# A change to a kernel

A Trainium2 kernel in Tile. Each change is traced through the code before it is run; then its result is given, and at the end why.

## The inputs

From the reference program:

~~~python
kernel_name = 'mk_gnn_resnorm_d2_gnn_r32_086d25'
~~~

The reference program's inputs, by name, type and shape:

~~~text
x: float32 [3125, 256]
src: int32 [53125]
dst: int32 [53125]
edge_attr_32: float32 [53125, 32]
edge_type_3: int32 [53125]
L0_gnn_w1q: float32 [256, 256]
L0_gnn_b1q: float32 [256]
L0_gnn_w1k: float32 [256, 256]
L0_gnn_b1k: float32 [256]
L0_gnn_w1v: float32 [256, 256]
L0_gnn_b1v: float32 [256]
L0_gnn_w1s: float32 [256, 256]
L0_gnn_b1s: float32 [256]
L0_gnn_g1: float32 [256]
L0_gnn_be1: float32 [256]
L0_gnn_w2q: float32 [256, 256]
L0_gnn_b2q: float32 [256]
L0_gnn_w2k: float32 [256, 256]
L0_gnn_b2k: float32 [256]
L0_gnn_w2v: float32 [256, 256]
L0_gnn_b2v: float32 [256]
L0_gnn_w2s: float32 [256, 256]
L0_gnn_b2s: float32 [256]
L0_gnn_g2: float32 [256]
L0_gnn_be2: float32 [256]
L1_gnn_W: float32 [3, 3, 256, 256]
L1_gnn_root: float32 [3, 256, 256]
L1_gnn_bias: float32 [3, 256]
L1_gnn_nn_w: float32 [256, 32]
L1_gnn_nn_b: float32 [256]
~~~

## The kernel

This version passes the check below. Parts that the changes do not touch are left out, as marked.

~~~python
from contextlib import ExitStack
import concourse.bass as bass
import concourse.tile as tile
from concourse import mybir
from concourse.masks import make_identity
from concourse._compat import with_exitstack
F32 = mybir.dt.float32
BF16 = mybir.dt.bfloat16
F8 = mybir.dt.float8e4
I32 = mybir.dt.int32
AF = mybir.ActivationFunctionType
OP = mybir.AluOpType
AX = mybir.AxisListType
PSUM = bass.MemoryType.PSUM
DRAM = bass.MemoryType.DRAM
P = 128
N = 3125
NT = 25
NP = NT * P
NL = N - (NT - 1) * P
D = 256
H = 4
HD = D // H
HC = HD + 1
AC = H * HC
R = 3
E = 53125
T = 416
EP = T * P
TF = E // P
TR = E - TF * P
# ... lines 32 to 34 left out
KA = 98
KB = ND * R
PADDST = KA * ND - 1
DD = 32
PW = 36
G = 8
NG = T // G
CH = 8
NCH = T // CH
ZROW = EP
BIG = 1e30
EPS = 1e-5
FP = 64
PR = T // 2
Q4 = T // 4
# ... lines 50 to 56 stand in the diff
KW = D + 1
SLACK = 2
def last_group(i, rows):
# ... lines 60 to 65 stand in the diff
        if i == len(values) or values[i] != values[first]:
            yield first, i, values[first]
            first = i
def bc(ap, axis, n):
    a = ap.unsqueeze(axis)
    shape = list(a.shape)
    shape[axis] = n
    return a.to_broadcast(shape)
def rows_of(idx):
    return bass.IndirectOffsetOnAxis(ap=idx, axis=0)
def view(t, offset, ap):
    a = t[:] if not isinstance(t, bass.AP) else t
    return bass.AP(tensor=a.tensor, offset=a.offset + offset, ap=ap)
def floor42(V, sp, v, shape, name):
    qi = sp.tile(shape, I32, name=name + "_i")
# ... lines 81 to 84 left out
    V.scalar_tensor_tensor(m, q, -float(KN), v, op0=OP.mult, op1=OP.add)
    t = sp.tile(shape, F32, name=name + "_t")
    for op, d in ((OP.is_lt, 1.0), (OP.is_ge, -1.0)):
        edge = 0.0 if op == OP.is_lt else float(KN)
        V.tensor_single_scalar(t, m, edge, op=op)
# ... lines 90 to 93 left out
def gnn_kernel(ctx: ExitStack, tc: tile.TileContext, A, out):
    nc = tc.nc
    V, S, TE, GP, SY = nc.vector, nc.scalar, nc.tensor, nc.gpsimd, nc.sync
    const = ctx.enter_context(tc.tile_pool(name="look", bufs=1))
    dram = ctx.enter_context(tc.tile_pool(name="lookd", bufs=1, space=DRAM))
    pen_d = dram.tile([FP + EP + 2 * P], F32, name="pen_rows")
    ld_d = dram.tile([EP], F32, name="ld_rows")
    kv_1 = dram.tile([NP, KV], F32, name="kv_tab1")
    ident = const.tile([P, P], F32, name="identf")
    make_identity(nc, ident)
    ones = const.tile([P, P], F32, name="oness")
    V.memset(ones, 1.0)
    src_c = const.tile([P, T], I32, name="src_c")
    nr_c = const.tile([P, T], F32, name="nr_c")
# ... lines 108 to 114 stand in the diff
    k_high = const.tile([P, Q4], F32, name="k_high")
    flag = const.tile([1, 1], I32, name="flag")
    xT = const.tile([P, 2, NP], F32, name="xT")
    nnw = const.tile([P, D], F32, name="nnwf")
    L = dict(ident=ident, nnw=nnw, ones=ones, src_c=src_c, nr_c=nr_c, kr_c=kr_c, g_off=g_off, q_row=q_row, k_off=k_off,
             g_low=g_low, g_high=g_high, k_low=k_low, k_high=k_high, pen_d=pen_d, ld_d=ld_d, kv_1=kv_1, xT=xT)
    with tc.tile_pool(name="lk", bufs=1) as sp, tc.tile_pool(name="lkw", bufs=2) as wp, \
            tc.tile_pool(name="lkps", bufs=1, space=PSUM) as ps, \
            tc.tile_pool(name="lkps2", bufs=2, space=PSUM) as ps2:
        x = sp.tile([P, NT, D], F32, name="xf")
# ... lines 125 to 128 left out
        rows = {}
        for name in ("dst", "src", "edge_type_3"):
            t = sp.tile([RB, B, P], I32, name=name + "_r")
            if name == "dst":
                GP.iota(t[:, B - 1, :].rearrange("r (a c) -> r a c", c=32), pattern=[[1, 4], [0, 32]], base=N,
# ... lines 134 to 142 left out
        w, bias = kv_weights(tc, A, 1, sp)
# ... lines 144 to 148 left out
        V.tensor_copy(d, rows["dst"])
# ... lines 150 to 155 left out
        first, last = ends[:, 0, :], ends[:, 1, :]
# ... lines 157 to 165 left out
        V.tensor_tensor(v[:, :, :P - 1], d[:, :, :P - 1], d[:, :, 1:], op=OP.subtract)
        V.tensor_reduce(worst[:RB, 0:1], v[:, :, :P - 1], AX.XY, OP.max)
        c = sp.tile([64, T], F32, name="c64")
        V.tensor_tensor(c, halves[:, 0, :], halves[:, 1, :], op=OP.subtract)
        V.tensor_reduce(worst[:64, 1:2], c, AX.X, OP.max)
        V.tensor_tensor(c[:, :T - 1], halves[:, 1, :T - 1], halves[:, 0, 1:], op=OP.subtract)
# ... lines 172 to 174 left out
        TE.transpose(wt, worst, ident)
        w1 = sp.tile([3, 1], F32, name="w1")
        V.tensor_reduce(w1, wt, AX.X, OP.max)
        wu = ps.tile([P, T], F32, name="smallps")[:1, :3]
        TE.transpose(wu, w1, ident[:3, :3])
        bad = sp.tile([1, 6], F32, name="bad")
        V.tensor_reduce(bad[:, 0:1], wu, AX.X, OP.max)
        r1 = sp.tile([1, T], F32, name="r1")
        for i, (tiles, width) in enumerate(((2, W2), (4, KN), (G, P))):
            n = T // tiles
# ... lines 185 to 191 stand in the diff
        V.tensor_tensor(ahead, first[:, G::G], ahead, op=OP.subtract)
        V.tensor_reduce(bad[:, 5:6], ahead, AX.X, OP.max)
        need = sp.tile([1, NG - 1], F32, name="need")
        least = [max([0] + [(i + 1) * m for m in (KM, P) for i in range(NT) if last_group(i, m) <= g])
                 for g in range(NG - 1)]
        for a, b, m in runs(least):
            V.memset(need[:, a:b], float(m))
        V.tensor_tensor(need, need, first[:, G::G], op=OP.subtract)
        V.tensor_reduce(bad[:, 4:5], need, AX.X, OP.max)
        lim = sp.tile([1, PR], F32, name="lim")
        for a, b, m in runs([query_blocks(g) for g in range(NG)]):
            V.memset(lim[:, 4 * a:4 * b], float(m * P - W2 if m < NT else BIG))
        V.tensor_tensor(lim, first[:, ::2], lim, op=OP.subtract)
# ... lines 205 to 227 left out
        _, dm = floor42(V, sp, d.rearrange("r b c -> r (b c)"), [RB, B * P], "d42")
# ... lines 229 to 232 left out
        V.tensor_copy(s_f, rows["src"])
        nr = sp.tile([RB, B, P], F32, name="nr")
        V.tensor_single_scalar(rows["dst"], rows["dst"], P - 1, op=OP.bitwise_and)
        V.tensor_copy(nr, rows["dst"])
        for col, u in ((src_c, s_f), (nr_c, nr), (kr_c, kr)):
# ... lines 238 to 240 left out
            V.tensor_copy(col, t)
        pid = sp.tile([P, 1], F32, name="pid")
        GP.iota(pid, pattern=[[0, 1]], base=0, channel_multiplier=1, allow_small_or_imprecise_dtypes=True)
        V.tensor_copy(q_row, first[:, ::2])
        ni = sp.tile([1, NG], I32, name="ni")
        V.tensor_single_scalar(ni, q_row[:, ::4], 7, op=OP.logical_shift_right)
        nf = sp.tile([1, NG], F32, name="nf")
        V.tensor_copy(nf, ni)
        V.tensor_scalar(g_off, nf, float(AC), None, op0=OP.mult)
# ... lines 250 to 256 stand in the diff
            t = sp.tile([P, 1], F32, name=f"pt{m}")
            for e in range(m, P, m):
                V.tensor_single_scalar(t, pid, float(e), op=OP.is_ge)
                V.scalar_tensor_tensor(pm, t, -float(m), pm, op0=OP.mult, op1=OP.add)
            b = ps.tile([P, T], F32, name="smallps")
            TE.matmul(b[:, :n], ones[:1, :], u, start=True, stop=True)
            V.tensor_scalar(low, b[:, :n], pm, None, op0=OP.is_le)
            V.tensor_scalar(high, low, -1.0, 1.0, op0=OP.mult, op1=OP.add)
        raw = sp.tile([P, 2, DD], F32, name="nnw_raw")
        SY.dma_start(raw, A["L1_gnn_nn_w"].rearrange("(k p) d -> p k d", p=P))
        t = ps2.tile([P, T], F32, name="colf")[:DD, :D]
        for k in range(2):
            TE.transpose(t[:, k * P:(k + 1) * P], raw[:, k, :], ident)
        for k in (0, 64):
            S.copy(nnw[k:k + DD, :], t)
            SY.dma_start(nnw[k + DD:k + DD + 1, :], A["L1_gnn_nn_b"].unsqueeze(0))
        for i in range(0, NT, 2):
# ... lines 274 to 281 left out
            st = wp.tile([P, 2, KV], F32, name="kvs")
            store_keys_values(tc, i, n, bias, pj, st, kv_1)
    go = nc.values_load(flag, min_val=0, max_val=1,
                        skip_runtime_bounds_check_because="the result of a comparison")
# ... lines 286 to 289 left out
def kv_weights(tc, A, n, sp):
    SY = tc.nc.sync
    w = sp.tile([P, 2, 2 * D], F32, name="wkv")
    bias = sp.tile([P, 2 * D], F32, name="bkv")
# ... lines 294 to 302 left out
def store_keys_values(tc, i, n, bias, pj, st, table):
    V, SY = tc.nc.vector, tc.nc.sync
    V.tensor_tensor(st[:, :n, :D], pj[:, :n, :D], bc(bias[:, :D], 1, n), op=OP.add)
    for u in range(n):
        v4 = st[:, u, D:].rearrange("p (h c) -> p h c", h=H)
        V.tensor_tensor(v4[:, :, :HD], pj[:, u, D:].rearrange("p (h c) -> p h c", h=H),
                        bias[:, D:].rearrange("p (h c) -> p h c", h=H), op=OP.add)
    V.memset(st[:, :n, D:].rearrange("p t (h c) -> p t h c", h=H)[:, :, :, HD:], 1.0)
    SY.dma_start(table[i * P:(i + n) * P, :].rearrange("(i p) c -> p i c", p=P), st[:, :n, :])
@with_exitstack
def sorted_edges(ctx: ExitStack, tc: tile.TileContext, A, out, L):
    nc = tc.nc
    V, S, TE, GP, SY = nc.vector, nc.scalar, nc.tensor, nc.gpsimd, nc.sync
    ident = L["ident"]
    def gather(dst, table, idx):
        return GP.indirect_dma_start(out=dst, out_offset=None, in_=table, in_offset=rows_of(idx))
    const = ctx.enter_context(tc.tile_pool(name="sc", bufs=1))
    dram = ctx.enter_context(tc.tile_pool(name="sd", bufs=1, space=DRAM))
    iota = const.tile([P, P], F32, name="iotas")
# ... lines 322 to 336 stand in the diff
    ident, iota, dram, gather, xT = L["ident"], L["iota"], L["dram"], L["gather"], L["xT"]
    scale = HD ** -0.5
    with tc.tile_pool(name="a1", bufs=1) as one, tc.tile_pool(name="kvf", bufs=6) as kp, \
            tc.tile_pool(name="a3", bufs=3) as sp, tc.tile_pool(name="a2", bufs=2) as sp2, \
            tc.tile_pool(name="qdp", bufs=2, space=PSUM) as qps, \
            tc.tile_pool(name="a1p", bufs=1, space=PSUM) as ps1, tc.manual_schedule():
        acc = one.tile([P, (NT + 1) * AC], F32, name="accf")
        al = one.tile([P, T + 2, H], F32, name="alf")
        stats = one.tile([P, 2, NT, 6], F32, name="bnst")
        neg = one.tile([G * H, G * H], F32, name="negi")
        soft = ps1.tile([P, 512], F32, name="soft")
        node = ps1.tile([P, 2, P], F32, name="nodeps")
        part = ps1.tile([P, 2, P], F32, name="partps")
        alt_p = soft[:G * H, :3 * P].rearrange("r (s e) -> r s e", s=3)
        less_p = soft[:, 3 * P:3 * P + G * H]
# ... lines 352 to 358 stand in the diff
            qw = sp.tile([P, D], F32, name="qw")
            _, at = nc.values_load_multi_w_load_instructions(
                L["q_row"][:, g * 4:g * 4 + 4], engines=[SY.engine], min_val=0, max_val=N + 3,
                skip_runtime_bounds_check_because="a pair's first dst: a node, or one of the padding's")
            for a in range(4):
                SY.dma_start(qw[a * W2:(a + 1) * W2, :], q_tab[bass.ds(at[a], W2), :])
            lds[g], qws[g] = ldb, qw
        def penalties(g):
            pn = sp.tile([G * H, 2 * P + 1], F32, name="pn")
            SY.dma_start(pn, view(L["pen_d"], g * G * P, [[P, G], [0, H], [1, 2 * P + 1]]))
            pns[g] = pn
        def rows(g, table):
            kv = kp.tile([P, G, KV], F32, name="kvg")
            for j in range(G):
                gather(kv[:, j, :], table[:, :], L["src_c"][:, g * G + j:g * G + j + 1])
            kvs[g] = kv
        def windows(g):
            oht = sp2.tile([P, 2, P], F32, name="oht")
            V.tensor_scalar(oht.rearrange("p k e -> p (k e)"), lds.pop(g), L["wid"], None, op0=OP.is_equal)
# ... lines 378 to 390 left out
        def turn(g):
            for s in range(3):
                TE.transpose(alt_p[:, s, :], al[:, g * G + s:g * G + s + G, :].rearrange("p t h -> p (t h)"), ident)
# ... lines 394 to 423 left out
        def add(g):
            if g % 4 == 0:
                tos[g // 4] = nc.values_load_multi_w_load_instructions(
                    L["g_off"][:, g:g + 4], engines=[V.engine], min_val=0, max_val=(NT - 1) * AC,
                    skip_runtime_bounds_check_because="the block of a group's first dst, at most that of the padding's")[1]
            po = pos.pop(g)
            for m, e in ((L["g_low"], 0), (L["g_high"], AC)):
                c = acc[:, bass.ds(tos[g // 4][g % 4] + e, AC)]
                V.scalar_tensor_tensor(c, po, m[:, g:g + 1], c, op0=OP.mult, op1=OP.add)
# ... lines 433 to 439 left out
        def finish(i):
            blk = slice(i * P, (i + 1) * P)
            q = {}
            def divide():
                a = acc[:, i * AC:(i + 1) * AC].rearrange("p (h c) -> p h c", h=H)
                rd = sp2.tile([P, H], F32, name="rdf")
                V.tensor_single_scalar(rd, a[:, :, HD], 1e-30, op=OP.max)
                V.reciprocal(rd, rd)
                q["a"] = sp2.tile([P, D], F32, name="naf")
                V.tensor_tensor(q["a"].rearrange("p (h c) -> p h c", h=H), a[:, :, :HD], bc(rd, 2, HD), op=OP.mult)
            def skip(p):
                for c in range(2):
                    for k in range(2):
                        TE.matmul(p[:, c, :], wqs[:, k, D + c * P:D + (c + 1) * P], xT[:, k, blk],
                                  start=(k == 0), stop=False)
                    TE.matmul(p[:, c, :], q["a"][:, c * P:(c + 1) * P], ident, start=False, stop=True)
            def keep(p):
                for c in range(2):
                    S.activation(xT[:, c, blk], p[:, c, :], AF.Identity, bias=cols[:, 0, c:c + 1])
            def stat():
                e = P if i < NT - 1 else NL
# ... lines 461 to 484 stand in the diff
                V.bn_aggr(mv[:, c, :], stats[:, c].rearrange("p i s -> p (i s)"))
            sc = one.tile([P, 2, 2], F32, name=f"sc{n}")
            S.activation(sc[:, 0, :], mv[:, :, 1], AF.Sqrt, bias=L["eps"])
            V.reciprocal(sc[:, 0, :], sc[:, 0, :])
            V.tensor_mul(sc[:, 0, :], sc[:, 0, :], cols[:, 1, :])
            V.tensor_mul(sc[:, 1, :], mv[:, :, 0], sc[:, 0, :])
            V.tensor_sub(sc[:, 1, :], cols[:, 2, :], sc[:, 1, :])
            return sc
        def normalise(sc, a, b):
            for c in range(2):
                y = xT[:, c, a:b]
                S.activation(y, y, AF.Identity, scale=sc[:, 0, c:c + 1], bias=sc[:, 1, c:c + 1])
                V.scalar_tensor_tensor(y, y, 0.1, y, op0=OP.mult, op1=OP.max)
        GP.iota(iota, pattern=[[1, P]], base=0, channel_multiplier=0, allow_small_or_imprecise_dtypes=True)
        for k in range(P // W2):
            GP.iota(L["wid"][k * W2:(k + 1) * W2, :], pattern=[[0, 1]], base=0, channel_multiplier=1,
# ... lines 501 to 503 left out
        for n in (1, 2):
# ... lines 505 to 515 left out
            else:
                w2, bias2 = kv_next
                kv_tab = dram.tile([NP, KV], F32, name="kv_tab2")
                normalise(sc, 0, 2 * P)
                for i in range(0, NT, 2):
                    m = min(2, NT - i)
                    pj = qps.tile([P, 2, 2, D], F32, name="qdf").rearrange("p a k c -> p a (k c)")
                    keys_values(tc, xT, i, m, w2, pj)
                    if i + 2 < NT:
                        normalise(sc, (i + 2) * P, min(i + 4, NT) * P)
                    if i % 8 == 0:
                        st = kp.tile([P, G, KV], F32, name="kvg")
                    store_keys_values(tc, i, m, bias2, pj, st[:, i % 8:i % 8 + m], kv_tab)
                    V.memset(acc[:, i * AC:(i + 2) * AC], 0.0)
            for g in range(2):
                rows(g, kv_tab)
            for i in range(QB):
                project_queries(i)
            for g in range(3):
                loads(n, g)
# ... lines 536 to 544 stand in the diff
                    loads(n, it + 3)
# ... lines 546 to 553 stand in the diff
                if it < NG:
                    queries(it, 1)
                    logits(it, 0)
                if 0 <= it - 4 < NG:
                    sums(it - 4)
                if 0 <= it - 2 < NG:
                    maxima(it - 2)
                if 0 <= it - 1 < NG:
                    turn(it - 1)
                if it < NG:
                    logits(it, 1)
                if 0 <= it - 2 < NG:
                    weigh(it - 2, G if it < NG else 4)
                if 0 <= it - 3 < NG:
                    nodes_of(it - 3)
                if 0 <= it - 4 < NG:
                    add(it - 4)
# ... lines 571 to 579 stand in the diff
                    keeps.append(lambda keep=keep: keep(part))
                    stat.append(f)
                elif i < NT:
                    project_queries(i)
                    i += 1
                while done < NT and it - 4 == last_group(done, P):
                    ready.append(finish(done))
                    ready[-1][0]()
                    done += 1
                if it + 1 < NG:
                    queries(it + 1, 0)
                if it + 2 < NG:
                    rows(it + 2, kv_tab)
                elif n == 2 and len(xrs) < 2:
# ... lines 594 to 614 left out
        mv = one.tile([KM, NT, 2], F32, name="mvl")
        rs = one.tile([KM, 2, NT], F32, name="rsl")
# ... lines 617 to 625 left out
        steps = [(i, min(4, NT - i)) for i in range(0, NT, 4)]
        normalise(sc, 0, 4 * KM)
        t = back(*steps[0])
        for s, (i, m) in enumerate(steps):
            if s + 1 < len(steps):
                j, k = steps[s + 1]
                normalise(sc, j * KM, (j + k) * KM)
                after = back(j, k)
            for u in range(m):
                st = sp.tile([KM, 6], F32, name="lnst")
                V.bn_stats(st, t[:KM, u, :])
                V.bn_aggr(mv[:, i + u, :], st)
            e = slice(i, i + m)
            S.activation(rs[:, 0, e], mv[:, e, 1], AF.Sqrt, bias=L["eps"][:KM])
            V.reciprocal(rs[:, 0, e], rs[:, 0, e])
            V.scalar_tensor_tensor(rs[:, 1, e], mv[:, e, 0], -1.0, rs[:, 0, e], op0=OP.mult, op1=OP.mult)
            y = xrs[i // 16][:, i % 16:i % 16 + m, :]
            for u in range(m):
                S.activation(y[:, u, :], t[:KM, u, :], AF.Identity, scale=rs[:, 0, i + u:i + u + 1],
# ... lines 645 to 820 stand in the diff
    V, S, TE, GP, SY = nc.vector, nc.scalar, nc.tensor, nc.gpsimd, nc.sync
    const = ctx.enter_context(tc.tile_pool(name="const", bufs=1))
    dram = ctx.enter_context(tc.tile_pool(name="dram", bufs=1, space=DRAM))
    def gather(dst, table, idx):
        return GP.indirect_dma_start(out=dst, out_offset=None, in_=table, in_offset=rows_of(idx))
    def scatter(table, idx, src):
        return GP.indirect_dma_start(out=table, out_offset=rows_of(idx), in_=src, in_offset=None)
    ident = const.tile([P, P], F32, name="ident")
    make_identity(nc, ident)
    iota = const.tile([P, T], F32, name="iota")
    GP.iota(iota, pattern=[[1, T]], base=0, channel_multiplier=0, allow_small_or_imprecise_dtypes=True)
    pidx = const.tile([P, 1], F32, name="pidx")
    GP.iota(pidx, pattern=[[0, 1]], base=0, channel_multiplier=1, allow_small_or_imprecise_dtypes=True)
    tcol = const.tile([RB, B], F32, name="tcol")
    GP.iota(tcol, pattern=[[RB, B]], base=0, channel_multiplier=1, allow_small_or_imprecise_dtypes=True)
    ones = const.tile([P, P], F32, name="ones")
    V.memset(ones, 1.0)
    eps = const.tile([P, 1], F32, name="eps")
    V.memset(eps, EPS)
    before = const.tile([P, P], F32, name="before")
    V.tensor_scalar(before, iota[:, :P], pidx, None, op0=OP.is_lt)
    after = const.tile([P, P], F32, name="after")
# ... lines 843 to 862 left out
    L = dict(ident=ident, iota=iota, pidx=pidx, tcol=tcol, ones=ones, eps=eps, before=before, after=after,
             src_i=src_i, dst_i=dst_i, first_k=first_k, first_d=first_d, pen_d=pen_d, last_k=last_k,
             last_d=last_d, con_k=con_k, con_d=con_d, row_k=row_k, row_d=row_d, rcnt=rcnt,
             attr_t=attr_t, part_a=part_a, part_k=part_k, h=h, dram=dram, gather=gather, scatter=scatter)
    sort_edges(tc, A, L)
    with tc.tile_pool(name="aw", bufs=1) as aw:
# ... lines 869 to 888 left out
    with tc.tile_pool(name="rw", bufs=1) as rw:
        nnw = rw.tile([DD + 1, D], F32, name="nnw")
        SY.dma_start(nnw[DD:DD + 1, :], A["L1_gnn_nn_b"].unsqueeze(0))
        with tc.tile_pool(name="nps", bufs=1, space=PSUM) as ps:
# ... lines 893 to 913 left out
def sort_edges(tc, A, L):
    nc = tc.nc
    V, S, TE, GP, SY = nc.vector, nc.scalar, nc.tensor, nc.gpsimd, nc.sync
    ident, iota, pidx, tcol, ones = (L[k] for k in ("ident", "iota", "pidx", "tcol", "ones"))
    before, after, dram = L["before"], L["after"], L["dram"]
# ... lines 919 to 922 left out
    with ExitStack() as ctx:
        sp = ctx.enter_context(tc.tile_pool(name="sort", bufs=1))
        keys = ("src", "dst", "key", "a", "b")
        col = {k: sp.tile([P, T], F32, name=k + "_col") for k in keys}
        rctx = ctx.enter_context(ExitStack())
        rp = rctx.enter_context(tc.tile_pool(name="rows", bufs=1))
        def rows(name, pad):
            t = rp.tile([RB, B, P], I32, name=name + "_rows")
            a = A[name]
            V.memset(t[:, B - 1, :], pad)
            n = (B - 1) * RB * P
            SY.dma_start(t[:, :B - 1, :], a[:n].rearrange("(b r c) -> r b c", b=B - 1, c=P))
            SY.dma_start(t[:TF - (B - 1) * RB, B - 1, :], a[n:TF * P].rearrange("(r c) -> r c", c=P))
            SY.dma_start(t[TF - (B - 1) * RB:, B - 1, :TR], a[TF * P:].unsqueeze(0))
            return t
# ... lines 938 to 940 left out
        V.tensor_copy(f["dst"], dst_r)
        V.scalar_tensor_tensor(f["key"], f["dst"], float(R), typ_r, op0=OP.mult, op1=OP.add)
        V.tensor_single_scalar(dst_r, dst_r, 5, op=OP.logical_shift_right)
# ... lines 944 to 949 left out
        with tc.tile_pool(name="sps0", bufs=2, space=PSUM) as ps:
# ... lines 951 to 956 left out
        wp = ctx.enter_context(tc.tile_pool(name="sortw", bufs=2))
        tp = ctx.enter_context(tc.tile_pool(name="sortt", bufs=2))
# ... lines 959 to 962 left out
        with tc.tile_pool(name="sps1", bufs=1, space=PSUM) as ps:
# ... lines 964 to 981 left out
        V.tensor_single_scalar(has, hist, 0.0, op=OP.is_gt)
        V.scalar_tensor_tensor(tab_s[:, 0, :], base, -float(ZROW), has, op0=OP.add, op1=OP.mult)
        V.tensor_reduce(cnt_d, hist.rearrange("p (n r) -> p n r", r=R), AX.X, OP.add)
        V.tensor_single_scalar(cnt_d, cnt_d, 0.0, op=OP.is_gt)
# ... lines 986 to 1003 left out
        with tc.tile_pool(name="sps2", bufs=2, space=PSUM) as ps:
            run = base
            for c in range(NCH):
# ... lines 1007 to 1010 left out
                ab = wp.tile([KA, CH * P], BF16, name="ab")
# ... lines 1012 to 1015 left out
                lo, hi = c * CH, min((c + 1) * CH, TF)
# ... lines 1017 to 1026 left out
                for j in range(CH):
# ... lines 1028 to 1032 left out
                    nxt = tp.tile([KA, KB], F32, name="run")
# ... lines 1034 to 1036 left out
                    V.scalar_tensor_tensor(junk, kb[:, j, :], col["key"][:, t:t + 1], before,
                                           op0=OP.is_equal, op1=OP.mult, accum_out=near[:, j:j + 1])
# ... lines 1039 to 1041 left out
                pos = wp.tile([P, CH], I32, name="pos")
                V.tensor_add(pos, near, far)
                for j in range(CH):
                    st = L["scatter"](rec[:, :], pos[:, j:j + 1], cb[:, j, :])
                    tc.declare_no_dep(st.ins, group="places", reason="a permutation's rows are distinct")
                    tc.add_to_no_dep_group("places", st.ins)
    with ExitStack() as ctx:
        sp = ctx.enter_context(tc.tile_pool(name="sorted", bufs=1))
        wp = ctx.enter_context(tc.tile_pool(name="sortedw", bufs=3))
        ps = ctx.enter_context(tc.tile_pool(name="sps3", bufs=2, space=PSUM))
        key_c = sp.tile([P, T], F32, name="key_c")
        dst_c = sp.tile([P, T], F32, name="dst_c")
        for c in range(NCH):
# ... lines 1055 to 1060 left out
            at = wp.tile([DD + 1, CH, P], F32, name="at")
# ... lines 1062 to 1070 left out
        for k, v, first, last, con in (("k", key_c, L["first_k"], L["last_k"], L["con_k"]),
                                       ("d", dst_c, L["first_d"], L["last_d"], L["con_d"])):
# ... lines 1073 to 1105 left out
def con_t(tc, L):
    nc = tc.nc
    with tc.tile_pool(name="ctps", bufs=2, space=PSUM) as ps:
# ... lines 1109 to 1114 left out
def attention(tc, n, inp, w, bias, gb, L):
    nc = tc.nc
    V, S, TE, GP, SY = nc.vector, nc.scalar, nc.tensor, nc.gpsimd, nc.sync
    ident, iota, ones, dram, h = L["ident"], L["iota"], L["ones"], L["dram"], L["h"]
    gather, scatter, part = L["gather"], L["scatter"], L["part_a"]
# ... lines 1120 to 1123 left out
    with tc.tile_pool(name="pj", bufs=3) as sp, tc.tile_pool(name="pjps", bufs=2, space=PSUM) as ps:
# ... lines 1125 to 1141 left out
    with ExitStack() as ctx:
        one = ctx.enter_context(tc.tile_pool(name="at1", bufs=1))
        end = one.tile([G * H, NG, 2], F32, name="end")
        with tc.tile_pool(name="at", bufs=2) as sp, tc.tile_pool(name="atone", bufs=1) as sp1, \
                tc.tile_pool(name="atps1", bufs=1, space=PSUM) as ps1, \
                tc.tile_pool(name="atps2", bufs=2, space=PSUM) as ps2:
            for g in range(NG):
# ... lines 1149 to 1179 left out
                for j in range(0, G, 2):
                    pp = ps2.tile([P, 2, 512], F32, name="pp")
# ... lines 1182 to 1187 left out
        with tc.tile_pool(name="fx", bufs=1) as sp, tc.tile_pool(name="fxw", bufs=2) as wp:
# ... lines 1189 to 1198 left out
            with tc.tile_pool(name="fxps", bufs=1, space=PSUM) as ps:
# ... lines 1200 to 1223 left out
            with tc.tile_pool(name="fxps2", bufs=2, space=PSUM) as ps:
                for b in range(B):
# ... lines 1226 to 1233 left out
                    st = scatter(part[:, :], L["last_d"][:, b:b + 1], la[:, b, :])
                    tc.declare_no_dep(st.ins, group=f"la{n}", reason="rows of different tiles")
                    tc.add_to_no_dep_group(f"la{n}", st.ins)
    with tc.tile_pool(name="nd", bufs=4) as sp:
# ... lines 1238 to 1246 left out
    with tc.tile_pool(name="bn", bufs=1) as sp, tc.tile_pool(name="bnw", bufs=3) as wp, \
            tc.tile_pool(name="bnps", bufs=1, space=PSUM) as ps:
# ... lines 1249 to 1271 left out
def layer_norm(tc, x, L, p=P):
    nc = tc.nc
    V, S = nc.vector, nc.scalar
    with tc.tile_pool(name="ln", bufs=1) as sp, tc.tile_pool(name="lnw", bufs=3) as wp:
        mv = sp.tile([p, NT, 2], F32, name="mv")
        for i in range(NT):
            st = wp.tile([p, 6], F32, name="st")
            V.bn_stats(st, x[:, i, :])
            V.bn_aggr(mv[:, i, :], st)
        rs = sp.tile([p, NT], F32, name="rs")
# ... lines 1282 to 1286 left out
def relational(tc, n, w, bias, nnw, L):
    nc = tc.nc
    V, S, TE, GP, SY = nc.vector, nc.scalar, nc.tensor, nc.gpsimd, nc.sync
    ident, iota, dram, h = L["ident"], L["iota"], L["dram"], L["h"]
    gather, scatter, part, attr_t = L["gather"], L["scatter"], L["part_k"], L["attr_t"]
    h_tab = dram.tile([NP, D], F32, name=f"h_tab{n}")
    for i in range(0, NT, 5):
        SY.dma_start(h_tab[i * P:(i + 5) * P, :].rearrange("(i p) c -> p i c", p=P), h[:, i:i + 5, :])
    with tc.tile_pool(name="ed", bufs=3) as sp, tc.tile_pool(name="edps", bufs=3, space=PSUM) as ps:
        for g in range(NG):
            s = slice(g * G, (g + 1) * G)
            at = sp.tile([DD + 1, G * P], F32, name="atl")
            SY.dma_start(at, attr_t[:, g * G * P:(g + 1) * G * P])
            xs = sp.tile([P, G, D], F32, name="xs")
# ... lines 1301 to 1304 left out
            for j in range(0, G, 2):
                ew = ps.tile([P, 2, D], F32, name="ew")
# ... lines 1307 to 1311 left out
            for j in range(0, G, 2):
                pp = ps.tile([P, 2, D], F32, name="ppk")
# ... lines 1314 to 1317 left out
    with tc.tile_pool(name="rf", bufs=1) as sp, tc.tile_pool(name="rfps", bufs=2, space=PSUM) as ps:
# ... lines 1319 to 1332 left out
    with tc.tile_pool(name="rn", bufs=3) as sp, tc.tile_pool(name="rnps", bufs=2, space=PSUM) as ps:
# ... lines 1334 to 1358 left out
def kernel(**inputs):
# ... lines 1360 to 1371 left out
    for i, (shape, dtype) in enumerate(_OUTS):
        dt = _mybir.dt.from_np(_np.dtype(dtype))
        outs.append(nc.dram_tensor(f"out_{i}_dram", shape, dt, kind="ExternalOutput").ap())
# ... lines 1375 to 1379 left out
~~~

## The check

Each version is built for the chip and then run in the instruction-level simulator with its race detector on. The run must end, and the outputs must be finite and agree with the reference within bounds. A version can fail by a data race, a semaphore race, a deadlock, NaN or inf, wrong values, a read of memory that it has not written, or a refusal by the build. The simulator fills memory that was never written with NaN and refuses most reads of bytes that still belong to an earlier tile. Tile gives a tile its slot at its first write; tiles of one tag take their slots in the order in which the code first writes them, while other ready work may be reordered; a deadlock over slots is found when the kernel is built. The race detector takes semaphore waits and drains, with what follows from them, as order. Queue order serves between TensorE's matmuls and transposes, except in the row-tile case below; on another engine it does not order a compute instruction's write after an earlier compute instruction's read, whatever the distance. It also counts as data races, when nothing orders them, two engines on one PSUM bank and 32-partition quadrant, reads included; two matmuls from different row tiles of one tiling mode into one bank and quadrant; and two Pool instructions in which different Q7 cores both read or both write the same 16 partitions, the cores being counted from each operand's start partition. A wait on an engine's compute instruction covers its earlier compute instructions. Most reads of SBUF or PSUM bytes last written under another tensor's name are refused, padding included.

## Change 1, to the kernel above

~~~diff
--- before.py
+++ after.py
@@ -50,7 +50,9 @@
 W2 = 32
 KV = D + AC
 QB = 4
-CLEAR = 5
+RT = 12
+KR = 3 * RT
+LAG = 3
 KN = 42
 KM = R * KN
 KT = NT * 3
@@ -60,6 +62,15 @@
     return min(NG - 1, int((E / N * rows * (i + 1) / P + SLACK) // G))
 def query_blocks(g):
     return min(NT, QB + max(0, g - 2) // 2)
+def node_steps():
+    at = []
+    for i in range(NT):
+        at.append(min(2 * last_group(i, KM) + 1 + LAG, 2 * NG))
+        if i and at[i] < 2 * NG:
+            at[i] = max(at[i], at[i - 1] + 4)
+    return at
+def ring_tiles(g):
+    return RT + sum(s < min(2 * g + LAG, 2 * NG) for s in node_steps())
 def runs(values):
     first = 0
     for i in range(1, len(values) + 1):
@@ -108,7 +119,7 @@
     kr_c = const.tile([P, T], F32, name="kr_c")
     g_off = const.tile([1, NG], I32, name="g_off")
     q_row = const.tile([1, PR], I32, name="q_row")
-    k_off = const.tile([1, Q4], I32, name="k_off")
+    k_off = const.tile([1, 2 * Q4], I32, name="k_off")
     g_low = const.tile([P, NG], F32, name="g_low")
     g_high = const.tile([P, NG], F32, name="g_high")
     k_low = const.tile([P, Q4], F32, name="k_low")
@@ -185,7 +196,7 @@
             V.tensor_tensor(r1[:, :n], last[:, tiles - 1::tiles], first[:, ::tiles], op=OP.subtract)
             V.tensor_scalar(r1[:, :n], r1[:, :n], -float(width - 1), None, op0=OP.add)
             V.tensor_reduce(bad[:, 1 + i:2 + i], r1[:, :n], AX.X, OP.max)
-        cleared = [(CLEAR + 1 + 2 * g) * KM for g in range(NG - 1)]
+        cleared = [ring_tiles(g) * KM for g in range(NG - 1)]
         ahead = sp.tile([1, NG - 1], F32, name="ahead")
         for a, b, m in runs([float(c - 2 * KN) if c < NT * KM else BIG for c in cleared]):
             V.memset(ahead[:, a:b], m)
@@ -250,7 +261,16 @@
         lo = sp.tile([1, NG], F32, name="lo")
         V.scalar_tensor_tensor(lo, nf, -float(P), first[:, ::G], op0=OP.mult, op1=OP.add)
         kq, km = floor42(V, sp, first[:, ::4], [1, Q4], "n42")
-        V.tensor_scalar(k_off, kq, float(KW), None, op0=OP.mult)
+        kn = sp.tile([1, 2, Q4], F32, name="kn")
+        ks = sp.tile([1, 2, Q4], F32, name="ks")
+        kt = sp.tile([1, 2, Q4], F32, name="kt")
+        for e in range(2):
+            V.tensor_scalar(kn[:, e, :], kq, float(e), None, op0=OP.add)
+        V.tensor_copy(ks, kn)
+        for e in range(KR, KT + 1, KR):
+            V.tensor_single_scalar(kt, kn, float(e), op=OP.is_ge)
+            V.scalar_tensor_tensor(ks, kt, -float(KR), ks, op0=OP.mult, op1=OP.add)
+        V.tensor_scalar(k_off.rearrange("o (a e) -> o e a", e=2), ks, float(KW), None, op0=OP.mult)
         for low, high, u, n, m in ((g_low, g_high, lo, NG, P), (k_low, k_high, km, Q4, KN)):
             pm = sp.tile([P, 1], F32, name=f"pm{m}")
             V.tensor_copy(pm, pid)
@@ -322,15 +342,11 @@
     wid = const.tile([P, 1], F32, name="wid")
     eps = const.tile([P, 1], F32, name="epss")
     V.memset(eps, EPS)
-    at_d = dram.tile([DD + 1, EP], F32, name="at_d")
-    L = dict(L, gather=gather, iota=iota, wid=wid, eps=eps, at_d=at_d, dram=dram)
+    ew_d = dram.tile([2 * NG, P, 4 * D], F32, name="ew_d")
+    L = dict(L, gather=gather, iota=iota, wid=wid, eps=eps, ew_d=ew_d, dram=dram)
     h_tab = dram.tile([NT * KM, D], F32, name="h_tab0")
     window_attention(tc, A, h_tab, L)
-    with tc.tile_pool(name="rx", bufs=1) as rx, tc.tile_pool(name="rwf", bufs=2) as wp:
-        h = L["xT"].rearrange("p k n -> p (k n)")[:KM].rearrange("p (i c) -> p i c", c=D)
-        acc = rx.tile([KM, KT + 2, KW], F32, name="kacc")
-        rc = rx.tile([KM, KT], F32, name="rck")
-        window_relational(tc, A, h_tab, out, h, acc, rc, L["nnw"], wp, L)
+    window_relational(tc, A, h_tab, out, L)
 def window_attention(tc, A, h_tab, L):
     nc = tc.nc
     V, S, TE, GP, SY = nc.vector, nc.scalar, nc.tensor, nc.gpsimd, nc.sync
@@ -352,7 +368,7 @@
         S.activation(neg, ident[:G * H, :G * H], AF.Copy, scale=-1.0)
         V.memset(al[:, 0, :], 0.0)
         V.memset(al[:, T + 1, :], 0.0)
-        kvs, qws, lds, pns, ohts, qds, fs, ohs, pos, tos, abs_ = ({} for _ in range(11))
+        kvs, qws, lds, pns, ohts, qds, fs, ohs, pos, tos = ({} for _ in range(10))
         def loads(n, g):
             ldb = sp.tile([P, 2 * P], F32, name="ldb")
             SY.dma_start(ldb, view(L["ld_d"], g * G * P, [[2 * P, 4], [0, W2], [1, 2 * P]]))
@@ -461,24 +477,6 @@
                 for c in range(2):
                     V.bn_stats(stats[:, c, i, :], xT[:, c, i * P:i * P + e])
             return divide, skip, keep, stat
-        def attribute_rows(g):
-            ab = sp2.tile([P, G, DD], F32, name="ab")
-            lo, m = g * G * P, min(G, TF - g * G)
-            if m < G:
-                V.memset(ab, 0.0)
-                SY.dma_start(ab[:TR, m, :], A["edge_attr_32"][TF * P:, :])
-            SY.dma_start(ab[:, :m, :], A["edge_attr_32"][lo:lo + m * P, :].rearrange("(t e) d -> e t d", e=P))
-            abs_[g] = ab
-        def turn_attributes(g):
-            ab = abs_.pop(g)
-            for k in range(2):
-                TE.transpose(node[:, k, :], ab[:, 4 * k:4 * k + 4, :].rearrange("e t d -> e (t d)"), ident)
-        def store_attributes(g):
-            at = sp2.tile([P, 2, P], F32, name="atr")
-            S.copy(at, node)
-            for t in range(4):
-                SY.dma_start(view(L["at_d"], (g * G + t) * P, [[EP, DD], [4 * P, 2], [1, P]]),
-                             at[t * DD:(t + 1) * DD])
         def norm(n):
             mv = one.tile([P, 2, 2], F32, name=f"mv{n}")
             for c in range(2):
@@ -536,9 +534,6 @@
             penalties(0)
             windows(0)
             queries(0, 0)
-            if n == 1:
-                SY.dma_start(L["at_d"][DD, :].rearrange("(p c) -> p c", p=P), bc(L["ones"][:, :T // 4], 1, 4))
-                attribute_rows(0)
             ready, keeps, stat, done, i = [], [], [], 0, QB
             for it in range(NG + 4):
                 if it + 3 < NG:
@@ -546,8 +541,6 @@
                 if it + 1 < NG:
                     penalties(it + 1)
                     windows(it + 1)
-                if n == 1 and it + 1 < NG:
-                    attribute_rows(it + 1)
                 for f in keeps:
                     f()
                 keeps = []
@@ -571,9 +564,6 @@
                 for f in stat:
                     f()
                 stat = []
-                if n == 1 and it < NG:
-                    turn_attributes(it)
-                    keeps.append(lambda g=it: store_attributes(g))
                 if ready:
                     _, skip, keep, f = ready.pop(0)
                     skip(part)
@@ -645,176 +635,216 @@
                              bias=rs[:, 1, i + u:i + u + 1])
             SY.dma_start(h_tab[i * KM:(i + m) * KM, :].rearrange("(i p) c -> p i c", p=KM), y)
             t = after
-def window_relational(tc, A, first, out, h, acc, rc, nnw, wp, L):
+def window_relational(tc, A, first, out, L):
     nc = tc.nc
     V, S, TE, GP, SY = nc.vector, nc.scalar, nc.tensor, nc.gpsimd, nc.sync
-    ident, iota, gather = L["ident"], L["iota"], L["gather"]
-    af = acc.rearrange("p k c -> p (k c)")
-    with tc.tile_pool(name="edf", bufs=3) as sp, tc.tile_pool(name="xsf", bufs=4) as xp, \
-            tc.tile_pool(name="rnf", bufs=2) as np_, \
-            tc.tile_pool(name="edpf", bufs=2, space=PSUM) as ps, \
+    ident, iota, gather, nnw, ew_d = (L[k] for k in ("ident", "iota", "gather", "nnw", "ew_d"))
+    h = L["xT"].rearrange("p k n -> p (k n)")[:KM].rearrange("p (i c) -> p i c", c=D)
+    NQ, XB, AB = 2 * NG, 6, 3
+    with tc.tile_pool(name="rx", bufs=1) as one, tc.tile_pool(name="edf", bufs=3) as sp, \
+            tc.tile_pool(name="ewf", bufs=6) as wp, tc.tile_pool(name="rnf", bufs=2) as np_, \
+            tc.tile_pool(name="edpf", bufs=3, space=PSUM) as ps, \
             tc.tile_pool(name="rnpf", bufs=1, space=PSUM) as ps1, tc.manual_schedule():
+        acc = one.tile([KM, KR, KW], F32, name="kacc")
+        af = acc.rearrange("p k c -> p (k c)")
+        rc = one.tile([KM, KT], F32, name="rck")
+        xs = one.tile([P, XB, G, KW], F32, name="xsf")
+        ab = one.tile([P, AB, G, 64], F32, name="abf")
+        ewp = ps1.tile([P, 2, 2, D], F32, name="ewp")
+        V.memset(ab, 0.0)
+        V.memset(ab[:, :, :, DD], 1.0)
+        V.memset(xs[:, :, :, D], 1.0)
+        ats, ohs, ews, pps, tos = {}, {}, {}, {}, {}
         def weights(n):
-            w = wp.tile([P, R + 1, 2, D], F32, name="rwt")
+            w = one.tile([P, R + 1, 2, D], F32, name="rwt")
             for r in range(R):
                 SY.dma_start(w[:, r], A["L1_gnn_W"][n, r].rearrange("(k p) c -> p k c", p=P))
             SY.dma_start(w[:, R], A["L1_gnn_root"][n].rearrange("(k p) c -> p k c", p=P))
-            b = wp.tile([KM, D], F32, name="rbt")
+            b = one.tile([KM, D], F32, name="rbt")
             SY.dma_start(b, A["L1_gnn_bias"][n].partition_broadcast(KM))
             return w, b
         def attributes(g):
-            at = sp.tile([P, 4, P], F32, name="atw")
-            av = L["at_d"][:, g * G * P:(g + 1) * G * P].rearrange("d (t k e) -> d k t e", k=2, e=P)
+            a, lo, m = ab[:, g % AB], g * G * P, min(G, TF - g * G)
+            if m < G:
+                SY.dma_start(a[:TR, m, :DD], A["edge_attr_32"][TF * P:, :])
+            SY.dma_start(a[:, :m, :DD], A["edge_attr_32"][lo:lo + m * P, :].rearrange("(t e) d -> e t d", e=P))
+        def turn_attributes(g):
+            t = ps1.tile([P, 4, P], F32, name="atp")
+            for a in range(4):
+                TE.transpose(t[:, a, :], ab[:, g % AB, 2 * a:2 * a + 2, :].rearrange("e k d -> e (k d)"), ident)
+            ats[g] = t
+        def keep_attributes(g):
+            at = np_.tile([P, 4, P], F32, name="atw")
+            S.copy(at, ats[g])
+            ats[g] = at
+        def edge_weights(q):
+            g, u = divmod(q, 2)
+            for a in range(2):
+                for k in range(2):
+                    r = slice(64 * k, 64 * k + DD + 1)
+                    TE.matmul(ewp[:, k, a, :], ats[g][r, 2 * u + a, :], nnw[r, :], start=True, stop=True)
+        def keep_weights(q):
+            ew = wp.tile([P, 4, D], F32, name="ewf")
             for k in range(2):
-                SY.dma_start(at[64 * k:64 * k + DD + 1], av[:, k])
-            ats[g] = at
-        def rows(n, g, table):
-            xs = xp.tile([P, G, KW], F32, name="xsf")
-            if n == 0:
-                GP.memset(xs[:, :, D:], 1.0)
+                S.copy(ew[:, k::2, :], ewp[:, k])
+            SY.dma_start(ew_d[q], ew.rearrange("p t c -> p (t c)"))
+            ews[q] = ew
+        def load_weights(q):
+            ew = wp.tile([P, 4, D], F32, name="ewf")
+            SY.dma_start(ew.rearrange("p t c -> p (t c)"), ew_d[q])
+            ews[q] = ew
+        def rows(g, table):
             for j in range(G):
-                gather(xs[:, j, :D], table[:, :], L["src_c"][:, g * G + j:g * G + j + 1])
-            xss[g] = xs
+                gather(xs[:, g % XB, j, :D], table[:, :], L["src_c"][:, g * G + j:g * G + j + 1])
         def keys(g):
             oh = sp.tile([P, G, KM], F32, name="ohkf")
             V.tensor_tensor(oh, bc(iota[:, :KM], 1, G), bc(L["kr_c"][:, g * G:(g + 1) * G], 2, KM), op=OP.is_equal)
             ohs[g] = oh
-        def edge_weights(q):
-            g, u = divmod(q, 2)
-            ew = ps.tile([P, 2, 2, D], F32, name="ewf")
-            for a in range(2):
-                for k in range(2):
-                    r = slice(64 * k, 64 * k + DD + 1)
-                    TE.matmul(ew[:, k, a, :], ats[g][r, 2 * u + a, :], nnw[r, :], start=True, stop=True)
-            ews[q] = ew
         def messages(q):
             g, u = divmod(q, 2)
-            x4 = xss[g][:, 4 * u:4 * u + 4, :D]
-            xk = x4.rearrange("p (a k) c -> p k a c", k=2)
-            V.tensor_tensor(xk, xk, ews.pop(q), op=OP.mult)
+            x4 = xs[:, g % XB, 4 * u:4 * u + 4, :D]
+            V.tensor_tensor(x4, x4, ews.pop(q), op=OP.mult)
             S.activation(x4, x4, AF.Relu)
         def products(n, q):
             g, u = divmod(q, 2)
             wide = D + (n == 0)
-            pp = ps.tile([KM, KW], F32, name="ppf")
-            for k in range(4):
-                j = 4 * u + k
-                TE.matmul(pp[:, :wide], ohs[g][:, j, :], xss[g][:, j, :wide], start=(k == 0), stop=(k == 3))
+            pp = ps.tile([P, 2 * D], F32, name="ppf")[:KM, :KW]
+            for j in range(4 * u, 4 * u + 4):
+                TE.matmul(pp[:, :wide], ohs[g][:, j, :], xs[:, g % XB, j, :wide],
+                          start=(j == 4 * u), stop=(j == 4 * u + 3))
             pps[q] = pp
         def add(n, q):
             g, u = divmod(q, 2)
             wide = D + (n == 0)
             if u == 0:
                 tos[g] = nc.values_load_multi_w_load_instructions(
-                    L["k_off"][:, g * 2:g * 2 + 2], engines=[V.engine], min_val=0, max_val=(KT - 1) * KW,
-                    skip_runtime_bounds_check_because="the block of a four's first dst, at most that of the padding's")[1]
+                    L["k_off"][:, g * 4:g * 4 + 4], engines=[V.engine], min_val=0, max_val=(KR - 1) * KW,
+                    skip_runtime_bounds_check_because="the places in the ring of a four's first block and of the next")[1]
             pp = pps.pop(q)
-            for m, e in ((L["k_low"], 0), (L["k_high"], KW)):
-                c = af[:, bass.ds(tos[g][u] + e, wide)]
+            for m, e in ((L["k_low"], 0), (L["k_high"], 1)):
+                c = af[:, bass.ds(tos[g][2 * u + e], wide)]
                 V.scalar_tensor_tensor(c, pp[:, :wide], m[:KM, q:q + 1], c, op0=OP.mult, op1=OP.add)
         def node(n, i, nxt, w, bias):
             k3 = slice(3 * i, 3 * i + 3)
+            a3 = acc[:, 3 * (i % RT):3 * (i % RT) + 3]
             q = {}
             def means():
                 if n == 0:
-                    V.tensor_single_scalar(rc[:, k3], acc[:, k3, D], 1.0, op=OP.max)
+                    V.tensor_single_scalar(rc[:, k3], a3[:, :, D], 1.0, op=OP.max)
                     V.reciprocal(rc[:, k3], rc[:, k3])
                 q["k"] = np_.tile([KM, 3, D], F32, name="mk")
-                V.tensor_tensor(q["k"], acc[:, k3, :D], bc(rc[:, k3], 2, D), op=OP.mult)
-                if n < 2:
-                    V.memset(acc[:, k3, :], 0.0)
+                V.tensor_tensor(q["k"], a3[:, :, :D], bc(rc[:, k3], 2, D), op=OP.mult)
+                V.memset(a3, 0.0)
                 q["m"] = np_.tile([P, 2, R + 1, KM], F32, name="mts")
                 if n == 2:
                     q["x"] = np_.tile([KM, D], F32, name="xres")
                     SY.dma_start(q["x"], first[i * KM:(i + 1) * KM, :])
             def turn(c):
-                t = ps1.tile([P, 4 * KM], F32, name="mtf")
+                if c and q["end"]:
+                    t = ps.tile([P, 2 * D], F32, name="ppf")
+                else:
+                    t = ps1.tile([P, 2 * D], F32, name="mtf")
                 for b in range(3):
                     TE.transpose(t[:, b * KM:(b + 1) * KM], q["k"][:, b, c * P:(c + 1) * P], ident[:KM, :KM])
-                TE.transpose(t[:, 3 * KM:], h[:, i, c * P:(c + 1) * P], ident[:KM, :KM])
+                TE.transpose(t[:, 3 * KM:4 * KM], h[:, i, c * P:(c + 1) * P], ident[:KM, :KM])
                 S.copy(q["m"][:, c, :R].rearrange("p r (b k) -> p b r k", b=3),
                        t[:, :3 * KM].rearrange("p (b r k) -> p b r k", b=3, r=R))
-                S.copy(q["m"][:, c, R], t[:, 3 * KM:])
+                S.copy(q["m"][:, c, R], t[:, 3 * KM:4 * KM])
             def product(c):
                 if c == 0:
-                    q["o"] = ps1.tile([KM, D], F32, name="opf")
-                o = q["o"]
+                    pool, name = (ps, "ppf") if i == NT - 1 else (ps1, "opf")
+                    q["o"] = pool.tile([P, 2 * D], F32, name=name)[:KM, :D]
                 for r in range(R + 1):
-                    TE.matmul(o, q["m"][:, c, r, :], w[:, r, c, :], start=(r + c == 0), stop=(r == R and c == 1))
-                if c == 0:
+                    TE.matmul(q["o"], q["m"][:, c, r, :], w[:, r, c, :], start=(r + c == 0), stop=(r == R and c == 1))
+            def total():
+                y = h[:, i, :]
+                V.tensor_add(y, q["o"], bias)
+                if n < 2:
+                    SY.dma_start(nxt[i * KM:(i + 1) * KM, :], y)
                     return
-                V.tensor_add(h[:, i, :], o, bias)
-                if n < 2:
-                    SY.dma_start(nxt[i * KM:(i + 1) * KM, :], h[:, i, :])
-                    return
-                y = h[:, i, :]
                 V.tensor_add(y, y, q["x"])
                 st = np_.tile([KM, 6], F32, name="st")
                 V.bn_stats(st, y)
-                mv = np_.tile([KM, 2], F32, name="mvr")
-                V.bn_aggr(mv, st)
-                rs = np_.tile([KM, 1], F32, name="rsr")
-                S.activation(rs, mv[:, 1:2], AF.Sqrt, bias=L["eps"][:KM])
-                V.reciprocal(rs, rs)
-                V.tensor_scalar(y, y, mv[:, 0:1], rs, op0=OP.subtract, op1=OP.mult)
+                q["v"] = sp.tile([KM, 2], F32, name="mvr")
+                V.bn_aggr(q["v"], st)
+                q["r"] = sp.tile([KM, 1], F32, name="rsr")
+                S.activation(q["r"], q["v"][:, 1:2], AF.Sqrt, bias=L["eps"][:KM])
+            def norm():
+                y = h[:, i, :]
+                V.reciprocal(q["r"], q["r"])
+                V.tensor_scalar(y, y, q["v"][:, 0:1], q["r"], op0=OP.subtract, op1=OP.mult)
                 e = min((i + 1) * KM, N)
                 SY.dma_start(out[i * KM:e, :], y[:e - i * KM])
-            return [means, lambda: turn(0), lambda: turn(1), lambda: product(0), lambda: product(1)]
-        def start(n):
-            attributes(0)
-            attributes(1)
-            keys(0)
-            edge_weights(0)
-            edge_weights(1)
-        ats, xss, ohs, ews, pps, tos = {}, {}, {}, {}, {}, {}
-        S.memzero(acc[:, :3 * CLEAR, :])
-        start(0)
-        wb, table = weights(0), first
+            q["end"] = node_steps()[i] >= NQ - 2
+            return [means, lambda: turn(0), lambda: turn(1), lambda: product(0), lambda: product(1), total] + \
+                ([norm] if n == 2 else [])
+        for g in range(AB):
+            attributes(g)
+        for g in range(2):
+            turn_attributes(g)
+            keep_attributes(g)
+        attributes(AB)
+        turn_attributes(2)
+        keys(0)
+        for q in range(3):
+            edge_weights(q)
+            if q < 2:
+                keep_weights(q)
+        S.memzero(acc)
+        table, begin = first, node_steps()
         SY.dma_start(h, first.rearrange("(i p) c -> p i c", p=KM))
+        w, b = weights(0)
         for n in range(3):
-            w, b = wb
-            if n < 2:
-                wb = weights(n + 1)
             nxt = L["dram"].tile([NT * KM, D], F32, name=f"h_tab{n + 1}") if n < 2 else None
-            steps, i = [], 0
-            rows(n, 0, table)
-            messages(0)
-            for q in range(2 * NG):
-                g, u = divmod(q, 2)
-                if n == 0 and CLEAR + q < NT:
-                    i0 = 3 * (CLEAR + q)
-                    S.memzero(acc[:, i0:i0 + 3 if CLEAR + q < NT - 1 else KT + 2, :])
-                if u == 0:
-                    if g + 2 < NG:
-                        attributes(g + 2)
-                    if g + 1 < NG:
-                        rows(n, g + 1, table)
-                if q + 1 < 2 * NG:
-                    messages(q + 1)
-                if q:
-                    add(n, q - 1)
-                products(n, q)
+            parts = {}
+            for g in range(4):
+                rows(g, table)
+            for s in range(NQ + 1):
+                g, u = divmod(s, 2)
+                if u == 0 and g + 4 < NG:
+                    rows(g + 4, table)
+                if n == 0 and s < NQ:
+                    if u == 0 and g + 2 < NG:
+                        keep_attributes(g + 2)
+                    if s + 2 < NQ:
+                        keep_weights(s + 2)
+                elif n:
+                    if s + 4 < NQ:
+                        load_weights(s + 4)
+                if s < NQ:
+                    messages(s)
+                if s:
+                    products(n, s - 1)
+                for q in range(s - LAG, s - LAG + 1 if s < NQ else NQ):
+                    if q >= 0:
+                        add(n, q)
                 if u and g + 1 < NG:
                     keys(g + 1)
-                if q + 2 < 2 * NG:
-                    edge_weights(q + 2)
-                while i < NT and u == 0 and last_group(i, KM) < g:
-                    steps += node(n, i, nxt, w, b)
-                    i += 1
-                if steps:
-                    s = steps.pop(0)
-                    s()
-                    if s.__name__ == "means" and steps:
-                        steps.pop(0)()
-            add(n, 2 * NG - 1)
+                for f, _, _ in parts.pop(s, []):
+                    f()
+                for i in range(NT):
+                    if begin[i] == s:
+                        for k, f in enumerate(node(n, i, nxt, w, b)):
+                            if k == 0:
+                                f()
+                            else:
+                                parts.setdefault(s + k, []).append((f, i, k))
+                if n == 0:
+                    if s + 3 < NQ:
+                        edge_weights(s + 3)
+                    if u and g + 3 < NG:
+                        turn_attributes(g + 3)
+                    if u and g + 4 < NG:
+                        attributes(g + 4)
+                if n < 2 and s + 4 >= NQ and s < NQ:
+                    load_weights(s + 4 - NQ)
             if n < 2:
-                start(n + 1)
-            while i < NT:
-                steps += node(n, i, nxt, w, b)
-                i += 1
-            for s in steps:
-                s()
+                keys(0)
+            for f, _, _ in sorted(sum(parts.values(), []), key=lambda x: ((x[2] > 2) + (x[2] > 5), x[1], x[2])):
+                f()
             table = nxt
+            if n < 2:
+                w, b = weights(n + 1)
 @with_exitstack
 def general(ctx: ExitStack, tc: tile.TileContext, A, out, x):
     nc = tc.nc
~~~

### Trace

**Step 1. The diff in order.**
- Constants: `CLEAR` goes; `RT=12`, `KR=36`, `LAG=3` come. `node_steps` and `ring_tiles` are new.
- `k_off` grows to [1, 208] I32. `cleared` uses `ring_tiles(g)`. New tiles `kn`, `ks`, `kt` fold block numbers into the ring.
- `at_d` and the attribute work inside attention go. `ew_d` [104, 128, 1024] in DRAM comes.
- `window_relational` is rewritten: ring `acc` [126,36,257], fixed `xs` (6 slots) and `ab` (3 slots), one `ewp` (2 banks), tags `atp`, `mtf`, `opf` (1 buffer each), `ppf` (3), `ewf` (6). The node work is cut into parts at fixed steps.

**Step 2. Node steps.** E/N = 17, so `last_group(i, 126)` = (16.734(i+1)+2)//8: 2, 4, 6, 8, ..., 46 (i=21), 48 (22), 50 (23), 51 (24). `node_steps` gives 8, 12, 16, ..., 36, 42, ..., 96, 100, 104, 104. Gaps are 4 or more except for the last pair. At s=8 the adds have reached q=5, which is all of group 2. At s=104 `range(101, 104)` adds the last three before any node starts. The sums of a node are complete at `means`.

**Step 3. Are ring places free when an add writes them?** Group g adds at steps 2g+3 and 2g+4. Nodes with begin < 2g+3 ran `V.memset(a3, 0.0)` before, which is the count in `ring_tiles`. For g=0 that is 12 tiles, 1512 rows, while the first dst of group 1 is about 60. For g=20 it is 12+9=21 tiles, 2646 rows, against about 1265. The comparison feeds `bad[:, 5:6]` as before. After node 24 the tiles 0..11 were last cleared by nodes 13..24, so the next layer starts clean. The memset now runs in every layer.

**Step 4. Offsets.** `kn` is kq and kq+1, at most 75. `range(36, 76, 36)` is 36 and 72, so 75 becomes 3 and every value is at most 35, equal to `max_val=(KR - 1) * KW`. `"o (a e) -> o e a"` stores at 2a+e; `g*4:g*4+4` with `tos[g][2 * u + e]` reads quad 2g+u. These agree. Block 75 receives only `pp` rows below km in the padding's quads. Dsts up to 3128 lie in block 74, so it receives zeros.

**Step 5. Attributes.** `ab` is zeroed, column 32 set to 1.0, and DMAs write `:DD` only. A transpose of two tiles gives rows 0..32 and 64..96, which match `nnw[r, :]`. Product (a, k) is tile 4u+2a+k, and `ew[:, k::2, :]` places it so. k=0 and k=1 come from different row tiles, but `ewp[:, k]` is a 2 KiB bank each. That closes the row-tile question. For g=51, m=7 and tile 7 gets 5 rows; the remaining rows hold group 48's attributes. They are finite and belong to padding edges whose dst is at or above 3125, cut by `e = min((i + 1) * KM, N)`.

**Step 6. Attribute timing.** Before the loop: turns 0..2, keeps 0 and 1, edge weights 0..2, keep weights 0 and 1. At s=0: keep attributes 2, keep weights 2, edge weights 3 (group 1, kept). At s=1: keep weights 3, edge weights 4 (group 2, kept), turn 3, attributes 4 into slot 1, which was turned. At s=101 `keep_weights(103)` is the last. `atw` needs g and g+1 only, so two buffers suffice. `ewp` is always copied before its next write in the code, and Tile orders ScalarE and TensorE by bank.

**Step 7. Pools in the loop.** `rows(g+4)` at s=2g writes slot (g-2)%6; its last reader, `products` of q=2g-3, stands in step 2g-2. `ppf`: at step s quads s-1, s-2, s-3 live; s-4 was added one step earlier. `ewf` holds at most five of six. At s=100..103 weights 0..3 of the next layer are loaded from `ew_d`, all stored in layer 0. `ohkf` holds g and g+1 of three. `rwt` with one buffer is rewritten only after the tail's last `product`.

**Step 8. The tail.** It sorts the parts: turns of 23 and 24; then total of 22, products and total of 23, products and total of 24; then the norms. `mtf` is copied out in each turn. Each turn 1 takes a free `ppf`. Node 22's `opf` is read by its `total` before 23's `product(0)`. Node 24's output takes a `ppf`. `mvr` and `rsr` hold 22, 23 and 24 in three buffers. `mts` of 22 was last read by `product(1)` at s=104, before 24's turn.

**Step 9. Is `xres` with two buffers enough?** In layer 2 node 22 loads it at s=100, and nodes 23 and 24 both load at s=104. Node 22 reads its own in `total`, part 5, in the tail. So 24's DMA is written in the code before the release of the slot it takes. As dependencies: that DMA sits on SY and waits for VectorE's `total` of 22. That total needs `q["o"]` (finished at s=104), `bias` and an earlier `xres`. VectorE's work between `q["o"]` and that total is the `means` of 23 and 24, which do not read `xres`; the tail turns use TensorE and ScalarE. No later SY instruction is needed by 22's total. There is no cycle, only a late DMA. It would fail only if the manual schedule forbade other engines' ready work from passing the blocked DMA. The printed lines do not settle that.

**Step 10. Space.** PSUM: `ppf` 3 + `ewp` 2 + `atp`, `mtf`, `opf` = 8 banks, exactly full. SBUF: 37008+49344+6144+8192+1024 for the large single tiles, 24576 for `ewf`, about 12.3 KB and 20.6 KB for `edf` and `rnf`, roughly 160 KB. About 37 KB of constants bring it to about 192 KiB, under 208 KiB. The three tiles added to `lk` are 832 bytes each; the rest of that pool is left out.

**Step 11. Other operands.** `messages` now reads two SBUF tensors, both starting at partition 0, so VectorE's differing-quadrant hazard in the Trainium skill does not arise. Column D of `xs` is set once to 1.0, and gathers, products and Relu write only `:D`. `acc` is cleared by `S.memzero(acc)` before the first add. Tile tracks the store of `ew_d[q]` before its load.

**Step 12. Weighing.** No wrong value, unwritten read or bank conflict was found. The riskiest access is node 24's `xres` load, whose slot frees only with a later-written total. VectorE reaching that total without any SY work behind the load closes it. The forecast is a pass, with a build deadlock over this slot as the main alternative.

Verdict before the run: it passes the check (chance of passing: 66 in 100).

### Result

The version passed the check. It also gave the right result on a Trainium2 chip.

## Why change 1 passed

A near version deadlocked:

~~~text
DeadlockException: Deadlock detected!
Tile mvr_26725 (needed by I-26726, InstBNStatsAggregate from kernel.py::769) is waiting for a slot of tag 'mvr' (without tag= or offset=, a tile's tag is its name) of pool 'rnf' (bufs=2); all of that tag's slots are held by mvr_26691, mvr_26708.
If the tiles on a line above must be live at the same time, raise bufs= for their tag or give some of them another tag.
  line 1405, in kernel: with _tile.TileContext(nc) as tc:
~~~

From that version to this one:

~~~diff
--- before.py
+++ after.py
@@ -766,7 +766,7 @@
                 st = np_.tile([KM, 6], F32, name="st")
                 V.bn_stats(st, y)
-                q["v"] = np_.tile([KM, 2], F32, name="mvr")
+                q["v"] = sp.tile([KM, 2], F32, name="mvr")
                 V.bn_aggr(q["v"], st)
-                q["r"] = np_.tile([KM, 1], F32, name="rsr")
+                q["r"] = sp.tile([KM, 1], F32, name="rsr")
                 S.activation(q["r"], q["v"][:, 1:2], AF.Sqrt, bias=L["eps"][:KM])
             def norm():
~~~

The place that could most easily have broken is the end of layer 2, where three nodes are in flight together. `node_steps` gives begins 100, 104 and 104 for nodes 22, 23 and 24. The loop ends at s=104, so the `total` of 22 (due at 105) and of the other two fall into the final sort.

Its key `((x[2] > 2) + (x[2] > 5), x[1], x[2])` puts every `total` (k=5) before every `norm` (k=6). Each `total` first writes `mvr` and `rsr`, and only the `norm` reads them last. Three of each are therefore live, and `sp`, pool `edf`, has `bufs=3`.

The near version took them from `np_`, pool `rnf`, with two buffers. Its message says a `mvr` needed by an `InstBNStatsAggregate` waits while two others hold all slots. By the order of the code these are node 24's `V.bn_aggr(q["v"], st)` against nodes 22 and 23, whose releases come with norms written after it on the same engine; earlier nodes begin at least 4 steps apart, and each norm stands one step after its total.

The deciding rule comes from the message: tiles of one tag that must be live at the same time need that many slots. `xres` also has three loads over two slots. There the slot that node 24 needs is freed by 22's `total`, which needs nothing from node 24.

The trace in hindsight. The forecast was right. Step 8 decided it: it took the order of the tail from the sort key and counted "`mvr` and `rsr` hold 22, 23 and 24 in three buffers", the exact count on which the near version failed. Step 9 left open whether the manual schedule would let VectorE reach 22's `total` past the blocked `xres` load; the pass settles that the build finds no deadlock there. Step 12 named this load as the riskiest access, while the near version's fault was in `mvr`, already closed in step 8. Step 10 rested on a rough total of constants, and the rest of pool `lk` is left out; the build accepted the space.

To carry over. When the steps of several loop trips are cut up and a tail sorts them by stage, count for each tag how many tiles are first written before the first of them has its last read, and compare that with the `bufs` of its pool. Where the count is larger, as for `xres`, see whether that last read can run while the new tile's first write waits.
